# A change to a kernel

A Trainium2 kernel in raw Bass. Each change is traced through the code before it is run; then its result is given, and at the end why.

## The inputs

From the reference program:

~~~python
kernel_name = 'mk_adj_preln_d1_adj_r2_d87f23'
_drawn_inputs = setup_inputs
def setup_inputs(seed: int=0):
    np.random.seed(seed)
    _w = jnp.asarray
    def _rec_inputs():
        import jax
        import jax.numpy as jnp
        _gk = jax.random.key(seed)
        x = -0.0002928 + 1 * jax.random.normal(jax.random.fold_in(_gk, 1), (4096, 512), jnp.float32)
        _a = jax.random.bernoulli(jax.random.fold_in(_gk, 2), 0.000976562, (4096, 4096))
        _a = jnp.logical_or(_a, jnp.swapaxes(_a, -1, -2))
        _a = jnp.logical_or(_a, jnp.eye(4096, dtype=bool))
        _af = _a.astype(jnp.float32)
        adj = _af
        return (x, adj)
    x, adj = _rec_inputs()
    def _L0_gnn_setup():
        import jax, jax.numpy as jnp
        import numpy as np
        import math
        SENT_DIM = 512
        N_SENT = 2048
        key = jax.random.key(seed)
        ks = jax.random.split(key, 8)
        D = SENT_DIM
        s = 1.0 / math.sqrt(D)
        return {'sent_embed': jax.random.normal(ks[0], (N_SENT, D), dtype=jnp.float32), 'adj_tensor': jax.random.randint(ks[1], (N_SENT, N_SENT), 0, 2).astype(jnp.float32), 'W_q': jax.random.uniform(ks[2], (D, D), jnp.float32, -s, s), 'b_q': jax.random.uniform(ks[3], (D,), jnp.float32, -s, s), 'W_k': jax.random.uniform(ks[4], (D, D), jnp.float32, -s, s), 'b_k': jax.random.uniform(ks[5], (D,), jnp.float32, -s, s), 'W_v': jax.random.uniform(ks[6], (D, D), jnp.float32, -s, s), 'b_v': jax.random.uniform(ks[7], (D,), jnp.float32, -s, s)}
    _L0_gnn_all = _L0_gnn_setup()
    _L0_gnn_in = {k: v for k, v in _L0_gnn_all.items() if k in ('W_q', 'b_q', 'W_k', 'b_k', 'W_v', 'b_v')}
    del _L0_gnn_all
    return {'x': x, 'adj': adj, 'L0_gnn_W_q': _L0_gnn_in['W_q'], 'L0_gnn_b_q': _L0_gnn_in['b_q'], 'L0_gnn_W_k': _L0_gnn_in['W_k'], 'L0_gnn_b_k': _L0_gnn_in['b_k'], 'L0_gnn_W_v': _L0_gnn_in['W_v'], 'L0_gnn_b_v': _L0_gnn_in['b_v']}
def setup_inputs(seed=0):
    import zlib
    import numpy as np
    out = dict(_drawn_inputs(seed))
    spreads = {}
    factors = {'L0_gnn_W_q': 5.579,
     'L0_gnn_b_q': 8.0,
     'L0_gnn_W_k': 5.623,
     'L0_gnn_b_k': 8.0,
     'L0_gnn_b_v': 3.31}
    for name, (base, spread) in spreads.items():
        noise = np.random.default_rng([zlib.crc32(name.encode()), seed]).standard_normal(out[name].shape)
        drawn = base * np.exp(spread * noise) if base else spread * noise
        out[name] = jnp.asarray(drawn.astype(out[name].dtype))
    for name, factor in factors.items():
        out[name] = (out[name] * factor).astype(out[name].dtype)
    return out
~~~

## The kernel

This version passes the check below. Parts that the changes do not touch are left out, as marked.

~~~python
from contextlib import ExitStack
import concourse.bass as bass
from concourse import mybir
F32 = mybir.dt.float32
F16 = mybir.dt.float16
I32 = mybir.dt.int32
ALU = mybir.AluOpType
ACT = mybir.ActivationFunctionType
AX_X = mybir.AxisListType.X
ABSMAX = bass.bass_isa.ReduceOp.absmax
LARGEST = bass.bass_isa.ReduceOp.max
TOTAL = bass.bass_isa.ReduceOp.add
P = 128
NODES = 4096
DIM = 512
KC = DIM // P
TILES = NODES // P
QW = 512
QH = QW // 2
QT = QW // P
BLOCKS = NODES // QW
PAIRS = TILES // 2
STEPS = BLOCKS * PAIRS
QUAD = 4
QUADS = TILES // QUAD
# ... lines 26 to 30 left out
V_BUFS = 3
OPS = 7
A11, A12, A22, S1, S2, S3, S4, A21 = range(8)
T1, T3, T2, T4 = range(4)
CHUNK_ORDER = (0, 2, 1, 3)
EPS = 1e-5
SCALE = 1.0 / DIM ** 0.5
UNIT = 1.0e4
# ... lines 39 to 45 left out
def adj_preln_attention(nc, x, adj_t, wq, bq, wk, bk, wv_t, bv, out, g_dram, v_dram, h_dram):
    ctx = ExitStack()
    with ctx:
        def sb(name, shape, dt):
            return ctx.enter_context(nc.sbuf_tensor(name, shape, dt))
        def pb(name, shape, dt=F32):
            return ctx.enter_context(nc.psum_tensor(name, shape, dt))
        def sem(name):
            return ctx.enter_context(nc.semaphore(name))
# ... lines 55 to 61 left out
        o_rows = sb("o_rows", [P, QUAD, DIM], F32)
# ... lines 63 to 67 left out
        um_tmp = sb("um_tmp", [P, 2, QH], F32)
        dm_tmp = sb("dm_tmp", [P, 2, QH], F32)
        mm_tmp = sb("mm_tmp", [P, 2, QH], F32)
        bv_all = sb("bv_all", [P, DIM], F32)
        ident = sb("ident", [P, P], F32)
        zeros = sb("zeros", [P, P], F32)
# ... lines 74 to 78 left out
        u_cols = sb("u_cols", [P, KC], F32)
        dots = sb("dots", [P, TILES], F32)
        c_all = sb("c_all", [P, TILES], F32)
        mag = [sb("mag_v", [P, KC], F32), sb("mag_m", [P, KC + 1], F32)]
        mag_all = [sb("mag_all_v", [P, KC], F32), sb("mag_all_m", [P, KC + 1], F32)]
        top = [sb(f"top{k}", [P, 1], F32) for k in range(2)]
        up = [sb(f"up{k}", [P, 1], F32) for k in range(2)]
# ... lines 86 to 91 stand in the diff
        mean = sb("mean", [P, TILES], F32)
        var_eps = sb("var_eps", [P, TILES], F32)
        root = sb("root", [P, TILES], F32)
# ... lines 95 to 97 left out
        def in_slots(first, count):
            return slots[:, first:first + count, :, :].rearrange("p s t n -> p (s t n)")
        wv_raw = in_slots(6, 2).rearrange("p (k n) -> p k n", k=KC)
        wk_raw = in_slots(8, 2).rearrange("p (k n) -> p k n", k=KC)
        wq_raw = in_slots(10, 2).rearrange("p (k n) -> p k n", k=KC)
# ... lines 103 to 108 stand in the diff
        adj_buf = [adj_own[0][:, :, :], adj_own[1][:, :, :],
                   spare[:, 0:2 * QW].rearrange("p (t n) -> p t n", t=2)]
        x_rows = spare[:, 2 * QW:4 * QW].rearrange("p (t n) -> p t n", t=2)
# ... lines 112 to 114 left out
        x_quad = [o_rows[:, :, :],
                  p_buf[:, 0:4, :, :].rearrange("p a t n -> p (a t n)").bitcast(F32).rearrange("p (t n) -> p t n", t=QUAD)]
        normal = [acc[:, u, :] for u in range(2)]
        w_all = floor_b[:, :]
        dot_waste = half_min
        u_row = run_min[0:1, 0, :]
        bq_wide = row_acc[:, :].rearrange("p (k n) -> p k n", k=KC)
        a_bank = [pb(f"za{u}", [P, QW]) for u in range(2)]
        b_bank = pb("zb", [P, QW])
        d_bank = pb("zd", [P, QW])
        o_bank = [pb(f"o{t}", [P, DIM]) for t in range(QT)]
# ... lines 126 to 132 stand in the diff
        wv_loaded = sem("wv_loaded")
        wk_loaded = [sem(f"wk_loaded{e}") for e in range(KC)]
        wq_loaded = [sem(f"wq_loaded{e}") for e in range(KC)]
# ... lines 136 to 144 left out
        h_loaded = [sem(f"h_loaded{u}") for u in range(2)]
# ... lines 146 to 149 left out
        ident_zero = sem("ident_zero")
        ident_ready = sem("ident_ready")
# ... lines 152 to 159 stand in the diff
        u_ready = sem("u_ready")
        u_copied = sem("u_copied")
        w_copied = sem("w_copied")
# ... lines 163 to 166 left out
        kappa_ready = sem("kappa_ready")
# ... lines 168 to 179 left out
        h_hi_ready = sem("h_hi_ready")
        h_lo_ready = sem("h_lo_ready")
# ... lines 182 to 191 left out
        t_seq = sem("t_seq")
# ... lines 193 to 240 left out
        def block_h(s):
            return h_buf[s % 2][:, 0, :, :, :]
        def block_t(s):
            return h_buf[s % 2][:, 1, :, :, :].rearrange("p s k (j n) -> p s k j n", j=2)
        def h_loads(s):
            return (s + s % 2) // 2
# ... lines 247 to 263 left out
        def v_tile(k):
            return k if k < TILES - 2 else TILES - 2 + k - LATE if k >= LATE else -1
        LATE = QUAD * (QUADS + 1)
# ... lines 267 to 269 left out
        def _(sp):
# ... lines 271 to 299 left out
            def load_h(s):
# ... lines 301 to 306 left out
                sp.dma_start(block_h(s), h_dram[s]).then_inc(h_loaded[s % 2], 16)
# ... lines 308 to 319 left out
            def store_h(q):
                sp.wait_ge(h_lo_ready, QUAD * q + QUAD)
                sp.dma_start(h_dram[q], quad_h(q)).then_inc(h_stored[(q - 1) % 3], 16)
            def store_out(s, a):
                sp.wait_ge(finished, QUAD * s + a + 2)
                sp.dma_start(out_quads[s][:, a:a + 2, :], o_rows[:, a:a + 2, :]).then_inc(stored[a // 2], 16)
            for j, b in enumerate((bq, bk)):
                sp.dma_start(b_cols[:, j, :], b.rearrange("(k p) -> p k", p=P),
                             allow_slow_non_contiguous=True).then_inc(bias_loaded, 16)
            for e in range(KC):
                sp.dma_start(wk_raw[:, e, :], wk[e * P:(e + 1) * P, :]).then_inc(wk_loaded[e], 16)
            for e in range(KC):
                sp.dma_start(wq_raw[:, e, :], wq[e * P:(e + 1) * P, :]).then_inc(wq_loaded[e], 16)
# ... lines 333 to 341 left out
            for g in range(QUADS + 1):
                if 1 <= g < QUADS:
                    store_h(g)
                if g == QUADS - 1:
                    load_h(1)
                if 1 <= g < QUADS:
# ... lines 348 to 353 left out
                if g < QUADS:
                    store_v(2 * g)
                if g + 3 < QUADS:
# ... lines 357 to 366 left out
            for n in range(-3, STEPS):
# ... lines 368 to 374 left out
                if j == 0 and s + 2 < BLOCKS:
# ... lines 376 to 383 left out
                if s == BLOCKS - 1 and j == 9:
                    sp.wait_ge(half_min_ready, BLOCKS)
                    sp.dma_start(x_tail[:, :, :], x_quads[s][:, 2:4, :]).then_inc(x_tail_back, 16)
            last = BLOCKS - 1
            for t in range(QT):
                sp.wait_ge(finished, QUAD * last + t + 1)
                sp.dma_start(out_quads[last][:, t, :], o_rows[:, t, :]).then_inc(stored[t], 16)
            sp.wait_ge(stored[0], 16 * BLOCKS)
            sp.wait_ge(stored[1], 16 * BLOCKS)
# ... lines 393 to 395 left out
        def _(pool):
            nc.gpsimd.memset(zeros[:, :], 0.0).then_inc(zeros_ready, 1)
# ... lines 398 to 403 left out
            def find_floor(s):
# ... lines 405 to 407 left out
                nc.gpsimd.partition_all_reduce(floor_b[:, :], half_min[:, :], P, LARGEST).then_inc(floor_ready, 1)
            def sum_rows(s):
# ... lines 410 to 415 stand in the diff
            find_floor(0)
            for s in range(BLOCKS):
                if s + 1 < BLOCKS:
# ... lines 419 to 421 left out
        def _(pe):
            def transpose_h(t):
# ... lines 424 to 429 stand in the diff
            def project_v(t):
                pe.wait_ge(h_lo_ready, t + 1)
                pe.wait_ge(wv_lo_ready, KC)
                if t == 1:
                    pe.wait_ge(w_copied, 1)
                elif t == 0:
                    pe.wait_ge(u_copied, 1)
# ... lines 437 to 442 left out
                for k in range(KC):
                    for m, (a, b) in enumerate(HI_LO):
                        mm = pe.matmul(v_bank(t)[:, :], h[:, a, k, span], wv_pair[:, b, k, :],
                                       start=(k == 0 and m == 0), stop=(k == KC - 1 and m == 2))
                mm.then_inc(v_ready, 1)
            def project_g(q, i):
                pe.wait_ge(h_lo_ready, QUAD * q + QUAD)
# ... lines 450 to 455 left out
                for k in range(KC):
                    for m, (a, b) in enumerate(HI_LO):
                        mm = pe.matmul(gT_bank[:, :], m_pair[:, a, k, c * P:(c + 1) * P], h[:, b, k, :],
                                       start=(k == 0 and m == 0), stop=(k == KC - 1 and m == 2))
                mm.then_inc(gT_ready, 1)
            def of_h(s, half, cols):
                return [[block_h(s)[:, b, 2 * half + j, cols * QH:(cols + 1) * QH] for j in range(2)] for b in range(2)]
            def of_t(s, k):
                return [[block_t(s)[:, b, k, j, :] for j in range(2)] for b in range(2)]
            def product(i, bank, op, right, fresh):
                for j in range(2):
                    for m, (a, b) in enumerate(HI_LO):
                        mm = pe.matmul(bank[:, 0:QH], g_of(i)[:, a, op, j, :], right[b][j],
                                       start=(fresh and j == 0 and m == 0), stop=(j == 1 and m == 2),
                                       skip_group_check=not fresh)
                return mm
            def scores(i, piece):
                s, j = i // PAIRS, i % PAIRS
                a = a_bank[i % 2]
                if piece == 0:
                    if s == 0:
                        pe.wait_ge(g_lo_ready, 4 * (i // 2) + 3 + i % 2)
                    else:
                        pe.wait_ge(g_loaded[(i - PAIRS) % G_BUFS], 16 * ((i - PAIRS) // G_BUFS + 1))
                        if j == 0:
                            pe.wait_ge(h_loaded[s % 2], 16 * h_loads(s))
# ... lines 482 to 489 left out
                if piece == 1:
# ... lines 491 to 493 left out
                    product(i, a, S2, of_t(s, T2), False).then_inc(u2_ready, 1)
                    if i >= 1:
                        pe.wait_ge(d_copied, i)
                    product(i, d_bank, S3, of_t(s, T3), True).then_inc(zd_ready, 1)
                if piece == 2:
                    pe.wait_ge(u2_copied, i + 1)
                    product(i, a, S1, of_t(s, T1), False).then_inc(u4_ready, 1)
                    pe.wait_ge(m7_copied, i + 1)
                    product(i, d_bank, A22, of_t(s, T4), False).then_inc(zd_ready, 1)
# ... lines 503 to 505 left out
            def weigh_v(n, t):
# ... lines 507 to 514 left out
                for kt in range(2):
                    for m, (a, b) in enumerate(((p_hi[n % 3], 0), (p_hi[n % 3], 1), (p_lo[n % 2], 0))):
                        mm = pe.matmul(o_bank[t][:, :], a[:, kt, span], v_buf[:, n % V_BUFS, kt, b, :],
                                       start=(j == 0 and kt == 0 and m == 0),
                                       stop=(j == PAIRS - 1 and kt == 1 and m == 2))
# ... lines 520 to 525 stand in the diff
            pe.wait_ge(zeros_ready, 1)
            for _ in range(WARM_UPS):
                pe.matmul(m_bank[0][:, 0:P], zeros[:, :], zeros[:, :], start=True, stop=True)
# ... lines 529 to 554 stand in the diff
            product_m(3)
            for k in range(PARTS):
                g, i = k // QUAD, k % QUAD
# ... lines 558 to 562 left out
                if v_tile(k) >= 0:
                    project_v(v_tile(k))
                elif 1 <= g <= QUADS:
# ... lines 566 to 570 left out
                if g + 1 < QUADS:
                    transpose_h(k + QUAD)
                if v_tile(k) >= 0 and 1 <= g <= QUADS:
# ... lines 574 to 580 left out
            pe.wait_ge(g_copied, KC * QUADS)
# ... lines 582 to 603 left out
        def _(act):
            def square_root(q):
                act.wait_ge(var_ready, q + 1)
                span = slice(q * QUAD, (q + 1) * QUAD)
                nc.scalar.activation(root[:, span], var_eps[:, span], ACT.Sqrt).then_inc(root_ready, 1)
# ... lines 609 to 615 left out
            def high_h(t):
# ... lines 617 to 621 left out
                nc.scalar.copy(quad_h(q)[:, 0, :, t % QUAD * P:(t % QUAD + 1) * P], hT_bank[t % 2][:, :, :]
                               ).then_inc(h_hi_ready, 1)
            def high_v(t):
# ... lines 625 to 628 left out
                nc.scalar.copy(v_buf[:, j % V_BUFS, t % 2, 0, :], v_bank(t)[:, :]).then_inc(v_hi_ready, 1)
            def copy_g(q, i):
# ... lines 631 to 634 left out
                nc.scalar.activation(to.rearrange("p t u n -> p u t n"),
                                     gT_bank[:, :].rearrange("p (u t n) -> p u t n", u=2, t=2),
                                     ACT.Identity, bias=u_cols[:, c:c + 1], scale=1.0).then_inc(g_copied, 1)
            def high_g(q, j):
                for u in range(2):
# ... lines 640 to 644 left out
                    nc.scalar.copy(g_of(pair)[:, 0, :, j, :], g_stage[:, 0:OPS, u, :]).then_inc(g_hi_ready, 1)
            def high_t(s, k):
                if s == 1:
# ... lines 648 to 654 stand in the diff
            def key_term(i, t):
                k = 2 * (i % PAIRS) + t
                return c_all[:, k:k + 1]
            def copy_m1(i):
# ... lines 659 to 661 left out
                if i == 0:
                    act.wait_ge(kappa_ready, 1)
                if i >= 1:
                    act.wait_ge(c11_added, i)
                nc.scalar.activation(mm_tmp[:, 0, :], a_bank[i % 2][:, 0:QH], ACT.Identity, bias=key_term(i, 0),
                                     scale=kappa[:, 0:1]).then_inc(m1_copied, 1)
            def copy_m2(i):
                act.wait_ge(zb_ready, i + 1)
                nc.scalar.activation(mm_tmp[:, 1, :], b_bank[:, 0:QH], ACT.Copy, scale=kappa[:, 0:1]
                                     ).then_inc(m2_copied, 1)
            def copy_u2(i):
# ... lines 673 to 675 left out
                nc.scalar.activation(um_tmp[:, 0, :], a_bank[i % 2][:, 0:QH], ACT.Identity, bias=key_term(i, 1),
                                     scale=kappa[:, 0:1]).then_inc(u2_copied, 1)
            def copy_m7(i):
                act.wait_ge(zd_ready, 2 * i + 1)
                nc.scalar.activation(dm_tmp[:, 1, :], d_bank[:, 0:QH], ACT.Copy, scale=kappa[:, 0:1]
                                     ).then_inc(m7_copied, 1)
            def copy_u4(i):
                act.wait_ge(u4_ready, i + 1)
                nc.scalar.activation(um_tmp[:, 1, :], a_bank[i % 2][:, 0:QH], ACT.Identity, bias=key_term(i, 1),
                                     scale=kappa[:, 0:1]).then_inc(u4_copied, 1)
            def copy_d(i):
                act.wait_ge(zd_ready, 2 * i + 2)
                nc.scalar.activation(dm_tmp[:, 0, :], d_bank[:, 0:QH], ACT.Copy, scale=kappa[:, 0:1]
                                     ).then_inc(d_copied, 1)
            def copy_c12(i):
# ... lines 691 to 693 left out
                nc.scalar.activation(slot(i)[:, 0, QH:QW], a_bank[i % 2][:, 0:QH], ACT.Identity, bias=key_term(i, 0),
                                     scale=kappa[:, 0:1]).then_inc(c12_copied, 1)
            def exp(n):
                act.wait_ge(lowered, n + 1)
                nc.scalar.activation(slot(n), slot(n), ACT.Exp, bias=log_p[:, 0:1], scale=-UNIT
                                     ).then_inc(p_ready, 1)
            def high_p(n):
# ... lines 701 to 703 left out
                nc.scalar.copy(p_hi[n % 3], slot(n)).then_inc(p_hi_ready, 1)
            def copy_o(s, t):
                act.wait_ge(o_done, QT * (PAIRS * s + PAIRS - 1) + t + 1)
                if s > 0:
                    act.wait_ge(stored[t // 2], 16 * s)
                act.wait_ge(t_lo_ready, KC * min(s + 2, BLOCKS))
                nc.scalar.copy(o_rows[:, t, :], o_bank[t][:, :]).then_inc(o_copied, 1)
            def high_wv(k):
                act.wait_ge(scales_ready, 1)
                nc.scalar.activation(wv_pair[:, 0, k, :], wv_raw[:, k, :], ACT.Copy, scale=up[0][:, 0:1]
                                     ).then_inc(wv_hi_ready, 1)
            def high_m(k):
# ... lines 716 to 721 stand in the diff
            high_h(0)
# ... lines 723 to 733 stand in the diff
                g, i = k // QUAD, k % QUAD
                begun, ended = opening_pair(k), opening_pair(k - 1)
                if begun >= 0:
                    copy_m1(begun)
                    copy_m2(begun)
# ... lines 739 to 750 stand in the diff
                        high_g(g - 1, 0)
                    if i == 0:
# ... lines 753 to 755 left out
                else:
                    high_v(v_tile(k))
# ... lines 758 to 762 left out
                if not between and k < LATE:
# ... lines 764 to 767 left out
                if g + 1 < QUADS:
                    high_h(k + QUAD)
# ... lines 770 to 781 stand in the diff
            high_t(1, 0)
            for i in range(PAIRS - 2, PAIRS + 2):
# ... lines 784 to 810 left out
            for n in range(1, STEPS):
                s, j = n // PAIRS, n % PAIRS
# ... lines 813 to 818 stand in the diff
                    copy_o(s - 1, 3)
# ... lines 820 to 828 stand in the diff
                if soon and not first:
                    high_p(n + 2)
                if s + 2 < BLOCKS:
# ... lines 832 to 840 left out
                    copy_d(n + LEAD)
                if first:
# ... lines 843 to 850 stand in the diff
            v = nc.vector
            links = [0]
            def link(ins):
                links[0] += 1
                ins.then_inc(scale_seq, 1)
                dve.wait_ge(scale_seq, links[0])
            def largest(dst, src):
                return v.tensor_reduce(dst, src, AX_X, ALU.max, apply_absolute_value=True)
            def magnitude(k):
                dve.wait_ge(mag_reduced, k + 1)
                link(v.tensor_reduce(top[k][:, :], mag_all[k][:, :], AX_X, ALU.max))
                link(v.tensor_scalar(top[k][:, :], top[k][:, :], TINY, None, ALU.max))
                link(v.tensor_scalar(up_inv[k][:, :].bitcast(I32), top[k][:, :].bitcast(I32), EXPONENT, None,
                                     ALU.bitwise_and))
                link(v.tensor_scalar(up_inv[k][:, :], up_inv[k][:, :], 1.0 / HEADROOM[k], None, ALU.mult))
                v.reciprocal(up[k][:, :], up_inv[k][:, :]).then_inc(scales_ready, 1)
                dve.wait_ge(scales_ready, k + 1)
# ... lines 868 to 880 left out
            def quad_var(q):
# ... lines 882 to 884 left out
                v.tensor_scalar(var_eps[:, span], mean_var[:, :, 1], EPS, None, ALU.add).then_inc(var_ready, 1)
            def quad_rstd(q):
                span = slice(q * QUAD, (q + 1) * QUAD)
                r = rstd[:, span]
                dve.wait_ge(root_ready, q + 1)
                v.reciprocal(r, root[:, span]).then_inc(newton_seq, 1)
                dve.wait_ge(newton_seq, 4 * q + 1)
                v.tensor_tensor(newton[:, :], r, r, ALU.mult).then_inc(newton_seq, 1)
                dve.wait_ge(newton_seq, 4 * q + 2)
                v.scalar_tensor_tensor(out=newton[:, :], in0=newton[:, :], scalar=-0.5, in1=var_eps[:, span],
                                       op0=ALU.mult, op1=ALU.mult).then_inc(newton_seq, 1)
                dve.wait_ge(newton_seq, 4 * q + 3)
                v.scalar_tensor_tensor(out=r, in0=newton[:, :], scalar=1.5, in1=r,
                                       op0=ALU.add, op1=ALU.mult).then_inc(newton_seq, 1)
                dve.wait_ge(newton_seq, 4 * q + 4)
                v.scalar_tensor_tensor(out=shift[:, span], in0=mean[:, span], scalar=-1.0, in1=r,
                                       op0=ALU.mult, op1=ALU.mult).then_inc(rstd_ready, 1)
            def row_dot(t):
                dve.wait_ge(normed, t + 1)
                dve.wait_ge(w_copied, 1)
                if t:
                    dve.wait_ge(dots_done, t)
                v.scalar_tensor_tensor(out=dot_waste[:, :], in0=normal[t % 2], scalar=0.0, in1=w_all,
                                       op0=ALU.max, op1=ALU.mult, accum_out=dots[:, t:t + 1]).then_inc(dots_done, 1)
# ... lines 909 to 914 stand in the diff
                h = quad_h(t // QUAD)
                span = slice(t % QUAD * P, (t % QUAD + 1) * P)
                dve.wait_ge(h_hi_ready, t + 1)
                v.tensor_tensor(h[:, 1, :, span], hT_bank[t % 2][:, :, :], h[:, 0, :, span], ALU.subtract
                                ).then_inc(h_lo_ready, 1)
            def low_v(t):
                dst = v_buf[:, t // 2 % V_BUFS, t % 2, :, :]
                dve.wait_ge(v_hi_ready, t + 1)
                v.tensor_tensor(dst[:, 1, :], v_bank(t)[:, :], dst[:, 0, :], ALU.subtract).then_inc(v_lo_ready, 1)
            def combine_g(q, j):
                done = 4 * (2 * q + j)
                dve.wait_ge(g_copied, KC * q + 2 * j + 2)
                v.tensor_tensor(g_stage[:, S1, :, :], g_stage[:, A21, :, :], g_stage[:, A22, :, :], ALU.add
                                ).then_inc(s_seq, 1)
                v.tensor_tensor(g_stage[:, S3, :, :], g_stage[:, A11, :, :], g_stage[:, A21, :, :], ALU.subtract
                                ).then_inc(s_seq, 1)
                dve.wait_ge(s_seq, done + 1)
                v.tensor_tensor(g_stage[:, S2, :, :], g_stage[:, S1, :, :], g_stage[:, A11, :, :], ALU.subtract
                                ).then_inc(s_seq, 1)
                dve.wait_ge(s_seq, done + 3)
                v.tensor_tensor(g_stage[:, S4, :, :], g_stage[:, A12, :, :], g_stage[:, S2, :, :], ALU.subtract
                                ).then_inc(s_seq, 1)
            def low_g(q, j):
                for u in range(2):
                    g = g_of(2 * q + u)
# ... lines 940 to 955 stand in the diff
                        dve.wait_ge(stored[0], 16 * (s - 2))
                    hi, lo = whole(0, 0)
                    v.tensor_tensor(stage[:, T1, :, :], hi, lo, ALU.add).then_inc(t_seq, 1)
                    hi, lo = whole(0, 1)
                    v.tensor_tensor(stage[:, T3, :, :], hi, lo, ALU.add).then_inc(t_seq, 1)
                if part == 1:
                    if s >= 3:
                        dve.wait_ge(stored[1], 16 * (s - 2))
                    dve.wait_ge(t_seq, done + 2)
                    v.tensor_tensor(stage[:, T1, :, :], stage[:, T3, :, :], stage[:, T1, :, :], ALU.subtract
                                    ).then_inc(t_seq, 1)
                    hi, lo = whole(1, 1)
                    v.tensor_tensor(stage[:, T2, :, :], hi, lo, ALU.add).then_inc(t_seq, 1)
                if part == 2:
                    dve.wait_ge(t_seq, done + 4)
                    v.tensor_tensor(stage[:, T3, :, :], stage[:, T2, :, :], stage[:, T3, :, :], ALU.subtract
                                    ).then_inc(t_seq, 1)
                    v.tensor_tensor(stage[:, T2, :, :], stage[:, T2, :, :], stage[:, T1, :, :], ALU.subtract
                                    ).then_inc(t_seq, 1)
                if part == 3:
                    hi, lo = whole(1, 0)
                    v.tensor_tensor(stage[:, T4, :, :], hi, lo, ALU.add).then_inc(t_seq, 1)
                    dve.wait_ge(t_seq, done + 7)
                    v.tensor_tensor(stage[:, T4, :, :], stage[:, T4, :, :], stage[:, T2, :, :], ALU.subtract
                                    ).then_inc(t_seq, 1)
            def low_t(s, k):
                stage = first_t_stage if s == 0 else o_rows
                t = block_t(s)[:, :, k, :, :].rearrange("p s j n -> p s (j n)")
                dve.wait_ge(t_hi_ready, KC * s + k + 1)
                v.tensor_tensor(t[:, 1, :], stage[:, k, :], t[:, 0, :], ALU.subtract).then_inc(t_lo_ready, 1)
            def add_c11(i):
# ... lines 987 to 990 left out
                v.tensor_tensor(slot(i)[:, 0, 0:QH], mm_tmp[:, 0, :], mm_tmp[:, 1, :], ALU.add).then_inc(c11_added, 1)
            def add_c2(i):
# ... lines 993 to 996 left out
                v.tensor_tensor(slot(i)[:, 1, :], um_tmp[:, :, :].rearrange("p a n -> p (a n)"),
                                dm_tmp[:, :, :].rearrange("p a n -> p (a n)"), ALU.add).then_inc(c2_added, 1)
            def weigh(i):
# ... lines 1000 to 1003 left out
                v.tensor_tensor(slot(i), slot(i), adj_buf[adj_slot(i)], ALU.mult).then_inc(weighted, 1)
            def negate(i):
                dve.wait_ge(weighted, i + 1)
                v.scalar_tensor_tensor(out=slot(i), in0=slot(i), scalar=0.0, in1=slot(i),
                                       op0=ALU.is_equal, op1=ALU.subtract).then_inc(negated, 1)
# ... lines 1009 to 1018 left out
            def halve_min(s):
# ... lines 1020 to 1023 left out
                v.tensor_scalar(half_min[:, :], half_min[:, :], -1.0, None, ALU.mult).then_inc(half_max_ready, 1)
            def lower(n):
# ... lines 1026 to 1028 left out
                v.tensor_tensor(slot(n), slot(n), floor_b[:, :].unsqueeze(1).to_broadcast([P, 2, QW]), ALU.add
                                ).then_inc(lowered, 1)
            def low_p(n):
# ... lines 1032 to 1034 left out
                v.tensor_tensor(p_lo[n % 2], slot(n), p_hi[n % 3], ALU.subtract).then_inc(p_lo_ready, 1)
            def add_up(n):
                s, j = n // PAIRS, n % PAIRS
                if s < BLOCKS - 1:
# ... lines 1039 to 1041 left out
                if j == 1:
                    if s:
                        dve.wait_ge(row_acc_ready, s)
                    v.tensor_tensor(acc[:, :, :], slot(n - 1), slot(n), ALU.add).then_inc(summed, 1)
                elif j > 1:
                    dve.wait_ge(summed, added(n - 1))
                    v.tensor_tensor(acc[:, :, :], acc[:, :, :], slot(n), ALU.add).then_inc(summed, 1)
            def halve_acc(s):
# ... lines 1050 to 1052 left out
                v.tensor_tensor(row_acc[:, :], acc[:, 0, :], acc[:, 1, :], ALU.add).then_inc(row_acc_ready, 1)
            def row_gain(s):
                sums = half_min[:, :].rearrange("p (t q) -> p t q", t=QT)
                dve.wait_ge(sums_ready, s + 1)
                v.tensor_tensor(sums, sums, ident[:, :].unsqueeze(1).to_broadcast([P, QT, P]), ALU.mult
                                ).then_inc(own_sums_ready, 1)
                dve.wait_ge(own_sums_ready, s + 1)
                v.tensor_reduce(row_sum[:, :], sums, AX_X, ALU.add).then_inc(row_sum_ready, 1)
# ... lines 1061 to 1063 left out
                v.tensor_scalar(row_out[:, :], row_inv[:, :], up_inv[0][:, 0:1], None, ALU.mult
                                ).then_inc(row_out_ready, 1)
            def add_bias(s, t):
                dve.wait_ge(row_out_ready, s + 1)
                dve.wait_ge(bv_loaded, 16)
                if s < BLOCKS - 1:
# ... lines 1070 to 1073 left out
                v.scalar_tensor_tensor(out=o_rows[:, t, :], in0=o_rows[:, t, :] if s < BLOCKS - 1 else o_bank[t][:, :],
                                       scalar=row_out[:, t:t + 1], in1=bv_all[:, :],
                                       op0=ALU.mult, op1=ALU.add).then_inc(biased, 1)
            def add_x(s, a, b, rows):
                dve.wait_ge(biased, QUAD * s + b)
                part = o_rows[:, a:b, :]
                v.scalar_tensor_tensor(out=part, in0=part, scalar=0.0, in1=rows,
                                       op0=ALU.max, op1=ALU.add).then_inc(finished, b - a)
            def largest_m(k):
                dve.wait_ge(m_ready, k + 1)
                return largest(mag[1][:, k:k + 1], m_bank[k][:, :])
            def low_m(k):
                dve.wait_ge(m_hi_ready, k + 1)
                v.scalar_tensor_tensor(out=m_pair[:, 1, k, :], in0=m_bank[k][:, :], scalar=up[1][:, 0:1],
                                       in1=m_pair[:, 0, k, :], op0=ALU.mult, op1=ALU.subtract
                                       ).then_inc(m_lo_ready, 1)
            def low_wv(k):
                dve.wait_ge(wv_hi_ready, k + 1)
                v.scalar_tensor_tensor(out=wv_pair[:, 1, k, :], in0=wv_raw[:, k, :], scalar=up[0][:, 0:1],
                                       in1=wv_pair[:, 0, k, :], op0=ALU.mult, op1=ALU.subtract
                                       ).then_inc(wv_lo_ready, 1)
            dve.wait_ge(zeros_ready, 1)
            dve.wait_ge(bias_loaded, 32)
# ... lines 1097 to 1115 stand in the diff
            last.then_inc(mag_ready, 1)
            low_h(0)
            low_h(1)
            row_dot(2)
            row_dot(3)
# ... lines 1121 to 1126 stand in the diff
                row_stats(t)
# ... lines 1128 to 1138 stand in the diff
            largest_m(1)
            largest_m(2)
            largest_m(3).then_inc(mag_ready, 1)
            for k in range(PARTS):
                g, i = k // QUAD, k % QUAD
                whole, half = opening_pair(k - 2), opening_pair(k - 1)
# ... lines 1145 to 1169 stand in the diff
                if i == 0 and 2 <= g <= QUADS + 1:
                    low_g(g - 2, 1)
                if g + 1 < QUADS:
                    low_h(k + QUAD)
                if k == LATE:
                    low_v(v_tile(k))
                elif half >= 0:
# ... lines 1177 to 1191 stand in the diff
                if k == LATE + 1:
# ... lines 1193 to 1199 stand in the diff
                        aggregate(QUAD * (g + 2) + t)
                    quad_var(g + 2)
                if i == 3 and g + 1 < QUADS:
# ... lines 1203 to 1242 left out
            for n in range(1, STEPS):
                s, j = n // PAIRS, n % PAIRS
                first = j == PAIRS - 2 and s + 1 < BLOCKS
# ... lines 1246 to 1265 left out
                if j == PAIRS - 2 and s + 1 < BLOCKS:
# ... lines 1267 to 1282 left out
                if s + 2 < BLOCKS:
                    if 7 <= j <= 10:
                        combine_t(s + 2, j - 7)
# ... lines 1286 to 1292 left out
            last = BLOCKS - 1
# ... lines 1294 to 1322 left out
~~~

## The check

Each version is built for the chip and then run in the instruction-level simulator with its race detector on. The run must end, and the outputs must be finite and agree with the reference within bounds. A version can fail by a data race, a semaphore race, a deadlock, NaN or inf, wrong values, a read of memory that it has not written, or a refusal by the build. The simulator fills memory that was never written with NaN and refuses most reads of bytes that still belong to an earlier tile.

## Change 1, to the kernel above

~~~diff
--- before.py
+++ after.py
@@ -86,6 +86,9 @@
         up_inv = [sb(f"up_inv{k}", [P, 1], F32) for k in range(2)]
         kappa = sb("kappa", [P, 1], F32)
         bq_bk = sb("bq_bk", [P, 1], F32)
+        bias_product = sb("bias_product", [P, KC], F32)
+        bias_part = sb("bias_part", [P, 1], F32)
+        root_first = sb("root_first", [P, 1], F32)
         b_cols = sb("b_cols", [P, 2, KC], F32)
         stats = sb("stats", [P, QUAD, 6], F32)
         mean_var = sb("mean_var", [P, QUAD, 2], F32)
@@ -103,6 +106,7 @@
         wv_pair = in_slots(16, 2).bitcast(F16).rearrange("p (s k n) -> p s k n", s=2, k=KC)
         m_pair = in_slots(18, 2).bitcast(F16).rearrange("p (s k n) -> p s k n", s=2, k=KC)
         g_stage = in_slots(14, 2).rearrange("p (o u n) -> p o u n", o=8, u=2)
+        h_keep = in_slots(2, 2).rearrange("p (k n) -> p k n", k=KC)
         first_t_stage = in_slots(4, 2).rearrange("p (k n) -> p k n", k=KC)
         quad_third = in_slots(12, 2).bitcast(F16).rearrange("p (s k n) -> p s k n", s=2, k=KC)
         g_last = spare[:, :].bitcast(F16)[:, 0:2 * OPS * 2 * P].rearrange("p (s o j n) -> p s o j n", s=2, o=OPS, j=2)
@@ -126,7 +130,7 @@
         m_bank = [a_bank[0], a_bank[1], b_bank, d_bank]
         hT_bank = [o_bank[u][:, :].rearrange("p (k n) -> p k n", k=KC) for u in range(2)]
         gT_bank = o_bank[3]
-        w_bank, bq_bk_bank, u_bank = o_bank[3], o_bank[2][:, 0:1], o_bank[2][:, KC:2 * KC]
+        w_bank, u_bank = o_bank[3], o_bank[2][:, 0:KC]
         u_row_bank = d_bank[0:1, :]
         def v_bank(t):
             return o_bank[3] if t == 1 or t == 3 else o_bank[0] if t == TILES - 1 else o_bank[2]
@@ -152,8 +156,11 @@
         zeros_ready = sem("zeros_ready")
         log_ready = sem("log_ready")
         wide_ready = sem("wide_ready")
-        bias_products_ready = sem("bias_products_ready")
-        bias_products_copied = sem("bias_products_copied")
+        w_ready = sem("w_ready")
+        bias_product_ready = sem("bias_product_ready")
+        bias_part_ready = sem("bias_part_ready")
+        bq_bk_ready = sem("bq_bk_ready")
+        h_kept = sem("h_kept")
         u_row_ready = sem("u_row_ready")
         u_row_copied = sem("u_row_copied")
         m_ready = sem("m_ready")
@@ -410,6 +417,8 @@
                 pool.wait_ge(row_acc_ready, s + 1)
                 pool.wait_ge(floor_ready, min(s + 2, BLOCKS))
                 nc.gpsimd.partition_all_reduce(half_min[:, :], row_acc[:, :], P, TOTAL).then_inc(sums_ready, 1)
+            pool.wait_ge(bias_part_ready, 1)
+            nc.gpsimd.partition_all_reduce(bq_bk[:, :], bias_part[:, :], P, TOTAL).then_inc(bq_bk_ready, 1)
             for k in range(2):
                 pool.wait_ge(mag_ready, k + 1)
                 nc.gpsimd.partition_all_reduce(mag_all[k][:, :], mag[k][:, :], P, ABSMAX).then_inc(mag_reduced, 1)
@@ -424,6 +433,8 @@
                 pe.wait_ge(normed, t + 1)
                 if t >= 2:
                     pe.wait_ge(h_lo_ready, t - 1)
+                if 2 <= t < QUAD + 2:
+                    pe.wait_ge(h_kept, t - 1)
                 for k in range(KC):
                     mm = pe.transpose(hT_bank[t % 2][:, k, :], normal[t % 2][:, k * P:(k + 1) * P], ident[:, :])
                 mm.then_inc(hT_ready, 1)
@@ -520,6 +531,8 @@
                 mm.then_inc(o_done, 1)
             def product_m(d):
                 for e in range(KC):
+                    if d == 0:
+                        pe.wait_ge(wq_loaded[e], 16)
                     mm = pe.matmul(m_bank[d][:, :], wk_raw[:, e, d * P:(d + 1) * P], wq_raw[:, e, :],
                                    start=(e == 0), stop=(e == KC - 1))
                 mm.then_inc(m_ready, 1)
@@ -529,26 +542,21 @@
             pe.wait_ge(wide_ready, KC)
             for e in range(KC):
                 pe.wait_ge(wk_loaded[e], 16)
-                pe.matmul(w_bank[:, :], bq_wide[:, e, :], wk_raw[:, e, :], start=(e == 0), stop=(e == KC - 1))
+                mm = pe.matmul(w_bank[:, :], bq_wide[:, e, :], wk_raw[:, e, :], start=(e == 0), stop=(e == KC - 1))
+            mm.then_inc(w_ready, 1)
+            product_m(0)
             for e in range(KC):
-                mm = pe.matmul(bq_bk_bank, bq_wide[:, e, :], b_cols[:, 1, e:e + 1],
-                               start=(e == 0), stop=(e == KC - 1))
-            mm.then_inc(bias_products_ready, 1)
-            for e in range(KC):
-                pe.wait_ge(wq_loaded[e], 16)
                 mm = pe.matmul(u_row_bank, b_cols[:, 1, e:e + 1], wq_raw[:, e, :],
                                start=(e == 0), stop=(e == KC - 1))
             mm.then_inc(u_row_ready, 1)
-            product_m(0)
             pe.wait_ge(ident_ready, 1)
             transpose_h(0)
             transpose_h(1)
+            product_m(1)
             pe.wait_ge(u_row_copied, 1)
-            pe.wait_ge(bias_products_copied, 1)
             for d in range(KC):
                 mm = pe.transpose(u_bank[:, d:d + 1], u_row[:, d * P:(d + 1) * P], ident[0:1, 0:1])
             mm.then_inc(u_ready, 1)
-            product_m(1)
             transpose_h(2)
             transpose_h(3)
             product_m(2)
@@ -648,7 +656,10 @@
                     act.wait_ge(gT_ready, KC * QUADS)
                     act.wait_ge(v_ready, TILES)
                     act.wait_ge(h_stored[0], 16 * 3)
-                act.wait_ge(t_seq, 8 * s + (3, 5, 6, 8)[k])
+                if s == 0:
+                    act.wait_ge(t_seq, k + 1)
+                else:
+                    act.wait_ge(t_seq, 8 * s - 4 + (3, 5, 6, 8)[k])
                 stage = first_t_stage if s == 0 else o_rows
                 nc.scalar.copy(block_t(s)[:, 0, k, :, :].rearrange("p j n -> p (j n)"), stage[:, k, :]
                                ).then_inc(t_hi_ready, 1)
@@ -716,6 +727,12 @@
                 act.wait_ge(scales_ready, 2)
                 nc.scalar.activation(m_pair[:, 0, k, :], m_bank[k][:, :], ACT.Copy, scale=up[1][:, 0:1]
                                      ).then_inc(m_hi_ready, 1)
+            def keep_h(t):
+                nc.scalar.copy(h_keep[:, :, t * P:(t + 1) * P], hT_bank[t % 2][:, :, :]).then_inc(h_kept, 1)
+            act.wait_ge(zeros_ready, 1)
+            nc.scalar.activation(root_first[:, :], zeros[:, 0:1], ACT.Sqrt)
+            act.wait_ge(w_ready, 1)
+            nc.scalar.copy(w_all, w_bank[:, :]).then_inc(w_copied, 1)
             square_root(0)
             normalise(0)
             normalise(1)
@@ -723,11 +740,17 @@
             high_h(1)
             normalise(2)
             normalise(3)
+            act.wait_ge(u_row_ready, 1)
+            nc.scalar.copy(u_row, u_row_bank).then_inc(u_row_copied, 1)
+            keep_h(0)
+            keep_h(1)
             high_h(2)
             high_h(3)
             act.wait_ge(wv_loaded, 16)
             for k in range(KC):
                 high_wv(k)
+            keep_h(2)
+            keep_h(3)
             square_root(1)
             normalise(4)
             for k in range(PARTS):
@@ -739,12 +762,6 @@
                 if ended >= 0:
                     copy_u4(ended)
                     copy_d(ended)
-                if k == 1:
-                    high_m(0)
-                    high_m(1)
-                if k == 2:
-                    high_m(2)
-                    high_m(3)
                 between = v_tile(k) < 0
                 if between or k == LATE:
                     if i == 2:
@@ -770,12 +787,17 @@
                 if k in (5, 6):
                     high_t(0, 2 * (k - 5))
                     high_t(0, 2 * (k - 5) + 1)
-                if i == 2 and g + 2 < QUADS:
-                    square_root(g + 2)
+                if k == 7:
+                    square_root(3)
                 if k + QUAD + 1 < TILES:
                     normalise(k + QUAD + 1)
+                if k in (1, 2):
+                    high_m(2 * k - 2)
+                    high_m(2 * k - 1)
                 if not between and 1 <= g <= QUADS:
                     copy_g(g - 1, i)
+                if i == 2 and g + 2 < QUADS and g != 1:
+                    square_root(g + 2)
                 if k == LATE - 3:
                     act.wait_ge(log_ready, 1)
                     nc.scalar.activation(exp_first[:, :], log_p[:, :], ACT.Exp)
@@ -813,6 +835,7 @@
                 first = j == PAIRS - 2 and s + 1 < BLOCKS
                 more = n + LEAD < STEPS
                 soon = n + 2 < STEPS
+                final = j == PAIRS - 1 and s == BLOCKS - 2
                 if n + LEAD - 1 < STEPS:
                     copy_c12(n + LEAD - 1)
                 if j == 0 and s >= 1:
@@ -820,9 +843,13 @@
                 if more:
                     copy_m1(n + LEAD)
                     copy_m2(n + LEAD)
+                if final:
+                    copy_o(s, 0)
                 if soon and not first:
                     for m in range(lowered_by(n - 1) + 1, lowered_by(n) + 1):
                         exp(m)
+                if final:
+                    copy_o(s, 1)
                 if more:
                     copy_u2(n + LEAD)
                     copy_m7(n + LEAD)
@@ -843,8 +870,9 @@
                     exp(n + 2)
                     high_p(n + 2)
                 if j == PAIRS - 1 and 0 <= s < BLOCKS - 1:
-                    copy_o(s, 0)
-                    copy_o(s, 1)
+                    if not final:
+                        copy_o(s, 0)
+                        copy_o(s, 1)
                     copy_o(s, 2)
         @block.vector
         def _(dve):
@@ -909,6 +937,7 @@
             def key_terms(q):
                 span = slice(q * QUAD, (q + 1) * QUAD)
                 dve.wait_ge(dots_done, QUAD * q + QUAD)
+                dve.wait_ge(bq_bk_ready, 1)
                 v.tensor_scalar(c_all[:, span], dots[:, span], bq_bk[:, 0:1], SCALE / UNIT, ALU.add, ALU.mult
                                 ).then_inc(c_ready, 1)
             def low_h(t):
@@ -940,16 +969,29 @@
                     dve.wait_ge(g_hi_ready, 4 * q + 2 * j + u + 1)
                     v.tensor_tensor(g[:, 1, :, j, :], g_stage[:, 0:OPS, u, :], g[:, 0, :, j, :], ALU.subtract
                                     ).then_inc(g_lo_ready, 1)
+            def combine_first_t(k):
+                stage = first_t_stage.rearrange("p k (j n) -> p k j n", j=2)
+                b11, b12, b21, b22 = [h_keep[:, 2 * half:2 * half + 2, cols * QH:(cols + 1) * QH]
+                                      for half in range(2) for cols in range(2)]
+                if k == T1:
+                    dve.wait_ge(h_kept, QUAD)
+                    ins = v.tensor_tensor(stage[:, T1, :, :], b12, b11, ALU.subtract)
+                if k == T3:
+                    ins = v.tensor_tensor(stage[:, T3, :, :], b22, b12, ALU.subtract)
+                if k == T2:
+                    dve.wait_ge(t_seq, T1 + 1)
+                    ins = v.tensor_tensor(stage[:, T2, :, :], b22, stage[:, T1, :, :], ALU.subtract)
+                if k == T4:
+                    dve.wait_ge(t_seq, T2 + 1)
+                    ins = v.tensor_tensor(stage[:, T4, :, :], b21, stage[:, T2, :, :], ALU.subtract)
+                ins.then_inc(t_seq, 1)
             def combine_t(s, part):
-                stage = (first_t_stage if s == 0 else o_rows).rearrange("p k (j n) -> p k j n", j=2)
-                h, done = block_h(s), 8 * s
+                stage = o_rows[:, :, :].rearrange("p k (j n) -> p k j n", j=2)
+                h, done = block_h(s), 8 * s - 4
                 def whole(half, cols):
                     return [h[:, b, 2 * half:2 * half + 2, cols * QH:(cols + 1) * QH] for b in range(2)]
                 if part == 0:
-                    if s == 0:
-                        dve.wait_ge(h_lo_ready, QUAD)
-                    else:
-                        dve.wait_ge(h_loaded[s % 2], 16 * h_loads(s))
+                    dve.wait_ge(h_loaded[s % 2], 16 * h_loads(s))
                     if s == 1:
                         dve.wait_ge(normed, TILES - QUAD)
                     if s >= 3:
@@ -1097,19 +1139,17 @@
             for k in range(KC):
                 v.tensor_scalar(bq_wide[:, k, :], zeros[:, :], b_cols[:, 0, k:k + 1], None, ALU.add
                                 ).then_inc(wide_ready, 1)
+            v.tensor_tensor(bias_product[:, :], b_cols[:, 0, :], b_cols[:, 1, :], ALU.mult).then_inc(bias_product_ready, 1)
+            dve.wait_ge(bias_product_ready, 1)
+            v.tensor_reduce(bias_part[:, :], bias_product[:, :], AX_X, ALU.add).then_inc(bias_part_ready, 1)
             for t in range(QUAD):
                 row_stats(t)
             for t in range(QUAD):
                 aggregate(t)
             quad_var(0)
             quad_rstd(0)
-            dve.wait_ge(bias_products_ready, 1)
-            v.tensor_copy(bq_bk[:, :], bq_bk_bank).then_inc(bias_products_copied, 1)
-            v.tensor_copy(w_all, w_bank[:, :]).then_inc(w_copied, 1)
             row_dot(0)
             row_dot(1)
-            dve.wait_ge(u_row_ready, 1)
-            v.tensor_copy(u_row, u_row_bank).then_inc(u_row_copied, 1)
             dve.wait_ge(wv_loaded, 16)
             for k in range(KC):
                 last = largest(mag[0][:, k:k + 1], wv_raw[:, k, :])
@@ -1121,6 +1161,8 @@
             magnitude(0)
             low_h(2)
             low_h(3)
+            dve.wait_ge(u_ready, 1)
+            v.tensor_copy(u_cols[:, :], u_bank).then_inc(u_copied, 1)
             for k in range(KC):
                 low_wv(k)
             for t in range(QUAD, 2 * QUAD):
@@ -1128,11 +1170,9 @@
             for t in range(QUAD, 2 * QUAD):
                 aggregate(t)
             quad_var(1)
-            dve.wait_ge(u_ready, 1)
-            v.tensor_copy(u_cols[:, :], u_bank).then_inc(u_copied, 1)
             dve.wait_ge(u_copied, 1)
+            link(largest(mag[1][:, KC:KC + 1], u_cols[:, :]))
             quad_rstd(1)
-            link(largest(mag[1][:, KC:KC + 1], u_cols[:, :]))
             link(v.tensor_scalar(mag[1][:, KC:KC + 1], mag[1][:, KC:KC + 1], 1.0 / DIM, None, ALU.mult))
             largest_m(0)
             key_terms(0)
@@ -1145,25 +1185,17 @@
                 seen_pair = opening_pair(k - 3)
                 if whole >= 0:
                     add_c2(whole)
-                if i == 3 and g + 2 < QUADS:
+                if i == 3 and g + 2 < QUADS and g != 1:
                     quad_rstd(g + 2)
+                if k < QUAD:
+                    low_v(k)
                 if i == 2 and 1 <= g <= QUADS:
                     combine_g(g - 1, 0)
                 if i == 0 and 2 <= g <= QUADS + 1:
                     combine_g(g - 2, 1)
-                if k == 0:
-                    magnitude(1)
-                    v.tensor_scalar(kappa[:, :], up_inv[1][:, :], SCALE / UNIT, None, ALU.mult).then_inc(kappa_ready, 1)
-                    link(v.tensor_scalar(u_cols[:, :], u_cols[:, :], up[1][:, 0:1], None, ALU.mult))
-                if k == 1:
-                    low_m(0)
-                    low_m(1)
-                if k == 2:
-                    low_m(2)
-                    low_m(3)
                 if k == LATE:
                     add_c11(half)
-                if 0 <= v_tile(k) and k < LATE:
+                if QUAD <= k < LATE and v_tile(k) >= 0:
                     low_v(v_tile(k))
                 if i == 2 and 1 <= g <= QUADS:
                     low_g(g - 1, 0)
@@ -1177,15 +1209,27 @@
                     add_c11(half)
                 if whole >= 0:
                     weigh(whole)
+                if k == 0:
+                    magnitude(1)
+                    v.tensor_scalar(kappa[:, :], up_inv[1][:, :], SCALE / UNIT, None, ALU.mult).then_inc(kappa_ready, 1)
+                    link(v.tensor_scalar(u_cols[:, :], u_cols[:, :], up[1][:, 0:1], None, ALU.mult))
+                if k == 7:
+                    quad_rstd(3)
                 if k + QUAD < TILES:
                     row_dot(k + QUAD)
                 if whole >= 0:
                     negate(whole)
                 if seen_pair >= 0:
                     see_min(seen_pair)
-                if k in (4, 5):
-                    combine_t(0, 2 * (k - 4))
-                    combine_t(0, 2 * (k - 4) + 1)
+                if k in (1, 2):
+                    low_m(2 * k - 2)
+                    low_m(2 * k - 1)
+                if k == 4:
+                    combine_first_t(T1)
+                    combine_first_t(T3)
+                if k == 5:
+                    combine_first_t(T2)
+                    combine_first_t(T4)
                 if k in (6, 7):
                     low_t(0, 2 * (k - 6))
                     low_t(0, 2 * (k - 6) + 1)
@@ -1193,7 +1237,7 @@
                     low_v(v_tile(k))
                 if 29 <= k < 33:
                     combine_t(1, k - 29)
-                if i == 1 and g + 2 < QUADS:
+                if (i == 1 and g != 1 or k == 6) and g + 2 < QUADS:
                     for t in range(QUAD):
                         row_stats(QUAD * (g + 2) + t)
                     for t in range(QUAD):
~~~

### Trace

1. Hunks in order.
- SBUF `bias_product`, `bias_part`, `root_first` are added, 24 bytes per partition by shape.
- `h_keep` becomes a view of slots 2-3.
- `bq_bk_bank` goes; `u_bank` moves to columns 0-3 of `o_bank[2]`.
- Semaphores `w_ready`, `bias_product_ready`, `bias_part_ready`, `bq_bk_ready`, `h_kept` replace the two bias-product ones.
- Pool gains one all-reduce.
- `transpose_h` waits on `h_kept`; `product_m(0)` waits on `wq_loaded`; the PE prologue is reordered.
- `high_t` uses new `t_seq` thresholds.
- ACT gains a first Sqrt, the w copy, the u_row copy and `keep_h`; `high_m`, `square_root` and the last early `copy_o` calls move.
- DVE gains the bias product and `combine_first_t`; `combine_t` is rebased; `low_v`, `low_m`, `magnitude(1)`, `quad_rstd(3)`, `row_stats` and the u_cols copy move.

2. Bias product. DVE has waited `bias_loaded` 32 before it multiplies the two halves of `b_cols`. `dve.wait_ge(bias_product_ready, 1)` orders the reduce that writes `bias_part`. Pool waits `bias_part_ready` 1, sums over 128 partitions into `bq_bk`, and raises `bq_bk_ready`. `key_terms` waits for that before reading `bq_bk[:, 0:1]`. The sum of bq*bk on every partition is what the removed matmul gave. All operands are SBUF, so Pool may touch them. Closed.

3. Can Pool's new first wait block the magnitudes? Its producer follows only `wide_ready` work on DVE, before any wait on Pool's `mag_reduced`. No cycle.

4. w and u_row. PE's last w matmul raises `w_ready`; ACT copies to `w_all` and raises `w_copied`, which `row_dot` and `project_v(1)` wait for. The u row is written in `d_bank`; ACT waits `u_row_ready`, copies, and PE waits `u_row_copied` before transposing it and, later, before `product_m(3)` overwrites `d_bank`. `u_bank` in `o_bank[2]` is read after `u_ready`, and `project_v(0)` waits `u_copied` before writing that bank. The first Sqrt reads `zeros` after `zeros_ready`; nobody reads `root_first`.

5. Does the prologue hang? ACT: w copy, `square_root(0)`, normalise 0 and 1, high_h 0 and 1, normalise 2 and 3, u_row copy, keep_h 0 and 1, high_h 2.
PE: w, M0, u row, transposes 0 and 1, M1, wait `u_row_copied`, transpose u, transposes 2 and 3. The u row precedes transpose 0, so ACT's `u_row_ready` is reachable.
DVE: row_dot 0 and 1, wv maxima, low_h 0 and 1, row_dot 2 and 3, `magnitude(0)`, low_h 2 and 3, then `u_ready`. Transpose 2 needs `h_lo_ready` 1 and `h_kept` 1, both earlier in their queues. `high_wv` needs `scales_ready` 1, from `magnitude(0)`, which needs only Pool. No cycle in the printed lines.

6. `h_kept` counts. keep_h(t) has no wait of its own, but it follows high_h(t) on ACT, whose copy raises `h_hi_ready` from the same bank; the wait lines inside high_h are left out. Transposes 2, 3, 4, 5 wait `h_kept` 1, 2, 3, 4, so each overwrite of `hT_bank[t % 2]` follows keep_h(t-2). Transpose 6 would overwrite tile 4, which is never kept. The range `2 <= t < QUAD + 2` is exact.

7. Do keep_h(0) on ACT and low_h(0) on DVE meet in `hT_bank[0]`? low_h waits only `h_hi_ready`, raised by high_h(0), and keep_h waits on nothing from DVE. Both are reads of one PSUM bank and quadrants, and no semaphore separates them. The same holds for tiles 1, 2 and 3. The Trainium skill's PSUM page says that on silicon a ScalarE read with a VectorE read of one bank also collides. No bytes are changed by either access, so a detector of conflicting accesses with a writer sees nothing. Whether the simulator's bank check counts read with read is not shown. This remains the main exposure, and is not closed by a line.

8. `h_keep` contents. ACT writes tiles 0 to 3 into columns 0-511 of slots 2-3; `combine_first_t(T1)` waits `h_kept` 4. Printed neighbours are slots 4-5 (T stage), 6-11 (weights), 12-19 (others); the left-out lines may hold further views. Pair scores that could fill slots 2-3 need block T operands, which come after low_t at k=6 and 7, later than the last h_keep read at k=5. Closed on the printed lines.

9. T algebra. Old: T1=b12-b11, T3=b22-b12, T2=b22-T1, T4=b21-T2. The comprehension runs half outside, cols inside, so its order b11, b12, b21, b22 matches `whole(half, cols)`. The new formulas match. Index constants are T1=0, T3=1, T2=2, T4=3, equal to the issue order. T2 waits `t_seq` 1 (T1 done); T4 waits 3 (T2 done). ACT waits k+1 for stage row k, each row being written once.

10. Rebase. Block 0 now gives 4 increments instead of 8. For s=1, done=4 and ACT's thresholds are 7, 9, 10, 12; for s=7, done=52 and the last is 60, equal to 4+7*8. DVE's `done + 2`, `done + 4`, `done + 7` use the same base. Any `t_seq` wait in left-out lines cannot be judged.

11. Loop k=0. DVE now runs low_v(0) before `magnitude(1)`. high_v(0) needs project_v(0), which needs `wv_lo_ready`, h_lo and `u_copied`, all earlier. ACT's high_m moved to the end of k=1 and 2, so ACT's k=0 needs no second scale. In k=1 ACT does normalise(6), which may need row_dot(4), at DVE k=0. high_m(0) then feeds low_m(0) after row_dot(5); that dot needs normed 6, from ACT k=0. `u_cols` is scaled and waited at k=0, ahead of copy_g at k=4. Closed.

12. Quad 3. Statistics move from k=5 to k=6; `g != 1` removes exactly k=5, 6 and 7 from the generic schedule. ACT's square_root(3) is at k=7 after high_h(11), which needs normalise(11) from k=6. DVE's quad_rstd(3) follows low_h(11) and precedes row_dot(11), whose normed 12 is ready. ACT's normalise(12) follows square_root(3) and gets `rstd_ready` from DVE k=7. Each quad is taken once, so `4 * q` newton counts hold.
Generic quads: at k=10 ACT does copy_g(1,2) before square_root(4); DVE asks for root 5 at k=11. low_g(1,0) on DVE k=10 uses high_g from earlier in ACT k=10. No cycle.

13. The `u_cols` maximum now comes before `quad_rstd(1)`. It waits `u_copied`, and its link is self-contained. mag[1] is complete before `mag_ready` 2 as before.

14. Final copies. Only n=111 (s=6, j=15) has `final`. copy_o(6,0) precedes the exp loop; copy_o(6,1) follows it. They need o_done 445 and 446. PE's interleaving of `weigh_v` with the score pieces is left out. `high_p(n + 2)` has prepared the weights of pair 111 by iteration 109 or 110, and the order 0,1,2,3 of `o_copied` is kept. The printed text shows no cycle.

15. Weighing. No fault is certain. The riskiest new access is keep_h reading `hT_bank` beside DVE; its overwrite is closed by `pe.wait_ge(h_kept, t - 1)`, while the read-read bank overlap could count as B. Second is the unseen PE order around n=111. The forecast is that the check passes.

Verdict before the run: it passes the check (chance of passing: 71 in 100).

### Result

The version failed with a data race.

~~~text
PsumBankConflict: PSUM bank conflict (core 0): Activation READ(o0) and the earlier DVE READ(o0) both use PSUM bank 4, partitions 0-31, and nothing orders them: the earlier instruction is DVE instruction #28 and engine Activation is only synchronized with DVE instructions through #23.
Prior Instruction I-15702 : DVE TensorTensor wait:S[h_hi_ready]>=1 out=[dt.float16@h_buf0_set+2048:[[8192, 128], [512, 4], [1, 128]]] in=[dt.float32@o0_set:[[512, 128], [1, 512]], dt.float16@h_buf0_set:[[8192, 128], [512, 4], [1, 128]]] op=AluOpType.subtract  update:S[h_lo_ready]++1
Current Instruction I-12174 : ACT TensorCopy out=[dt.float32@slots_set+2048:[[20480, 128], [512, 4], [1, 128]]] in=[dt.float32@o0_set:[[512, 128], [1, 512]]]  update:S[h_kept]++1
~~~

## Trying a fix

Step 7 found this fault. The current instruction, the ACT copy raising `h_kept`, is `keep_h(0)`. The earlier one, DVE #28, is `low_h(0)`'s subtract, waiting `h_hi_ready` 1 and raising `h_lo_ready`. Both read o0, bank 4; ACT's knowledge of DVE stops at #23. `keep_h` must wait for `h_lo_ready`.

~~~diff
--- before.py
+++ after.py
@@ -729,4 +729,5 @@
                                      ).then_inc(m_hi_ready, 1)
             def keep_h(t):
+                act.wait_ge(h_lo_ready, t + 1)
                 nc.scalar.copy(h_keep[:, :, t * P:(t + 1) * P], hT_bank[t % 2][:, :, :]).then_inc(h_kept, 1)
             act.wait_ge(zeros_ready, 1)
~~~

For tiles 0 to 3, `keep_h(t)` now follows `low_h(t)`. The bank's next DVE read, `low_h(t + 2)`, waits for a `high_h` that stands behind `keep_h(t)` on ACT. No cycle appears: of ACT's work `low_h(0)` and `low_h(1)` need only what is earlier, and `low_h(2)` and `low_h(3)` need `high_h(2)`, `high_h(3)` and `magnitude(0)`. A second fault in the left-out lines, in slots 2-3 or around the final copies, remains the larger risk. Chance of passing: 80 in 100.

The patched version passed the check.

The run confirms that the added wait cures the fault with the change kept; the patched version was not run on a chip. It gives up the overlap of each `keep_h` with its `low_h`, and `keep_h(1)` now also holds `high_h(2)` behind `low_h(1)`; `transpose_h(2)` already held it behind `low_h(0)`. A wait for `h_kept` in `low_h`, for the four kept tiles, would likely order the pair too, but no run tested it and it rests on left-out waits in `normalise`.

## Why change 1 failed

Two engines that use one PSUM bank and quadrant must be ordered, reads against reads included. The rule is in the message and in the Trainium skill's PSUM page. Before the change ACT read each transposed tile in `hT_bank` only in `high_h`: `low_h` waited for that read, and `transpose_h` waited for `low_h` before the next tile.

A chip would be exposed too: the page measured ScalarE-read with VectorE-read raising `PSUM_COLLISION`, with colliding readers mostly getting wrong data when the accesses overlap.

The trace in hindsight. Step 7 found the exact pair and then let it go. It argued that "a detector of conflicting accesses with a writer sees nothing". That was assumed, and the PSUM page that the step cites counts reads against reads. An unordered pair on a page-listed collision was reason enough to forecast a failure.

Step 15 then ranked the matter as a mere possibility.

The second exposure named, PE order around n=111, stands unchanged in the patched version, and that version passed.

To carry over. When a change adds an access by one engine to a PSUM bank and quadrant that another engine also uses, look for a wait that orders the two. Two reads need it as well: left unordered, they already count as a conflict.
